# Tensor-queue order of score matmuls and output transposes in the decoder body, and the GpSimd pacing of the bias add in the cross-attention loop

A Trainium2 kernel in raw Bass, reviewed for correctness before it was run.

## The reference

~~~python
import numpy as np
import jax
import jax.numpy as jnp
def _softmax(x, axis=-1):
    return jax.nn.softmax(x, axis=axis)
def _gelu(x):
    return jax.nn.gelu(x, approximate=True)
def _silu(x):
    return jax.nn.silu(x)
def _sigmoid(x):
    return jax.nn.sigmoid(x)
def _layernorm(x, axis=-1, eps=1e-05):
    m = jnp.mean(x, axis=axis, keepdims=True)
    v = jnp.var(x, axis=axis, keepdims=True)
    return (x - m) / jnp.sqrt(v + eps)
def _scatter_add(tgt, idx, src, axis=0):
    return tgt.at[idx].add(src)
def _segment_sum(src, seg, n):
    return jax.ops.segment_sum(src, seg, n)
kernel_name = 'mk_decoder_postln_d1_seqx_r4_3601ca'
def setup_inputs(seed: int=0):
    np.random.seed(seed)
    _w = jnp.asarray
    def _rec_inputs():
        import jax
        import jax.numpy as jnp
        _rk = jax.random.key(seed)
        x = -0.0003929 + 0.9999 * jax.random.normal(jax.random.fold_in(_rk, 1), (16, 256, 256), jnp.float32)
        _lenS = 256 - jax.random.randint(jax.random.fold_in(_rk, 7), (16,), 0, max(1, 256 // 4) + 1, jnp.int32)
        _lenS2 = 120 - jax.random.randint(jax.random.fold_in(_rk, 8), (16,), 0, max(1, 120 // 4) + 1, jnp.int32)
        _ctx_768P = jax.random.normal(jax.random.fold_in(_rk, 11), (16, 16, 192), jnp.float32)
        _ctx_768c = jax.random.dirichlet(jax.random.fold_in(_rk, 511), 0.3 * jnp.ones((16,), jnp.float32), (16, 120))
        _ctx_768t = jnp.einsum('bsk,bkd->bsd', _ctx_768c, _ctx_768P)
        _ctx_768t = _ctx_768t * jax.lax.rsqrt(jnp.mean(jnp.square(_ctx_768t)) + 1e-12) * 0.953939
        ctx_768 = -0.00055796 + 0.999787 * (_ctx_768t + 0.3 * jax.random.normal(jax.random.fold_in(_rk, 611), (16, 120, 192), jnp.float32))
        return (x, ctx_768)
    x, ctx_768 = _rec_inputs()
    def _L0_attn_setup():
        import math
        import jax, jax.numpy as jnp
        import numpy as np
        L, D, H, F = (4, 256, 16, 1024)
        HD = D // H
        EPS = 1e-05
        def get_alibi_slopes(num_heads):
            closest = 2 ** math.floor(math.log2(num_heads))
            base = 2 ** (-2 ** (-(math.log2(closest) - 3)))
            slopes = base ** np.arange(1, closest + 1)
            if closest != num_heads:
                extra_base = 2 ** (-2 ** (-(math.log2(2 * closest) - 3)))
                extra = extra_base ** np.arange(1, 2 * (num_heads - closest) + 1, 2)
                slopes = np.concatenate([slopes, extra])
            return jnp.asarray(slopes, dtype=jnp.float32)
        def build_mask(num_heads, T):
            pos = jnp.arange(T)
            dist = pos[None, :] - pos[:, None]
            alibi = get_alibi_slopes(num_heads)[:, None, None] * dist[None]
            causal = jnp.where(dist > 0, -jnp.inf, 0.0).astype(jnp.float32)
            return causal[None] + alibi
        def layer_norm(x, w, b):
            mu = jnp.mean(x, axis=-1, keepdims=True)
            var = jnp.mean(jnp.square(x - mu), axis=-1, keepdims=True)
            return (x - mu) * jax.lax.rsqrt(var + EPS) * w + b
        def mha(x, mask, Wi, bi, Wo, bo):
            B, T, _ = x.shape
            qkv = x @ Wi.T + bi
            q, k, v = jnp.split(qkv, 3, axis=-1)
            q = q.reshape(B, T, H, HD).transpose(0, 2, 1, 3)
            k = k.reshape(B, T, H, HD).transpose(0, 2, 1, 3)
            v = v.reshape(B, T, H, HD).transpose(0, 2, 1, 3)
            scores = jnp.einsum('bhqd,bhkd->bhqk', q, k) / math.sqrt(HD)
            scores = scores + mask[None]
            attn = jax.nn.softmax(scores, axis=-1)
            out = jnp.einsum('bhqk,bhkd->bhqd', attn, v)
            out = out.transpose(0, 2, 1, 3).reshape(B, T, D)
            return out @ Wo.T + bo
        key = jax.random.key(seed)
        ks = jax.random.split(key, 13)
        s = 0.02
        inp = {'x': jax.random.normal(ks[0], (2, 512, D), dtype=jnp.float32), 'in_proj_w': jax.random.normal(ks[1], (L, 3 * D, D), dtype=jnp.float32) * s, 'in_proj_b': jnp.zeros((L, 3 * D), dtype=jnp.float32), 'out_proj_w': jax.random.normal(ks[2], (L, D, D), dtype=jnp.float32) * s, 'out_proj_b': jnp.zeros((L, D), dtype=jnp.float32), 'ffn1_w': jax.random.normal(ks[3], (L, F, D), dtype=jnp.float32) * s, 'ffn1_b': jnp.zeros((L, F), dtype=jnp.float32), 'ffn2_w': jax.random.normal(ks[4], (L, D, F), dtype=jnp.float32) * s, 'ffn2_b': jnp.zeros((L, D), dtype=jnp.float32), 'ln1_w': jnp.ones((L, D), dtype=jnp.float32), 'ln1_b': jnp.zeros((L, D), dtype=jnp.float32), 'ln2_w': jnp.ones((L, D), dtype=jnp.float32), 'ln2_b': jnp.zeros((L, D), dtype=jnp.float32), 'final_w': jnp.ones((D,), dtype=jnp.float32), 'final_b': jnp.zeros((D,), dtype=jnp.float32)}
        return inp
    _L0_attn_all = _L0_attn_setup()
    _L0_attn_in = {k: v for k, v in _L0_attn_all.items() if k in ('in_proj_w', 'in_proj_b', 'out_proj_w', 'out_proj_b', 'ffn1_w', 'ffn1_b', 'ffn2_w', 'ffn2_b', 'ln1_w', 'ln1_b', 'ln2_w', 'ln2_b', 'final_w', 'final_b')}
    del _L0_attn_all
    def _L0_xattn_setup():
        import jax, jax.numpy as jnp
        import numpy as np
        IMAGE_DIM = 256
        TEXT_DIM = 192
        NUM_HEADS = 16
        HEAD_DIM = IMAGE_DIM // NUM_HEADS
        key = jax.random.key(seed)
        ks = jax.random.split(key, 14)
        B, N, M = (4, 1024, 128)
        s_img = 1.0 / np.sqrt(IMAGE_DIM)
        s_txt = 1.0 / np.sqrt(TEXT_DIM)
        s_ff = 1.0 / np.sqrt(2 * IMAGE_DIM)
        return {'x': jax.random.normal(ks[0], (B, N, IMAGE_DIM), jnp.float32), 'y': jax.random.normal(ks[1], (B, M, TEXT_DIM), jnp.float32), 'Wq': jax.random.normal(ks[2], (IMAGE_DIM, IMAGE_DIM), jnp.float32) * s_img, 'bq': jax.random.normal(ks[3], (IMAGE_DIM,), jnp.float32) * s_img, 'Wk': jax.random.normal(ks[4], (TEXT_DIM, IMAGE_DIM), jnp.float32) * s_txt, 'bk': jax.random.normal(ks[5], (IMAGE_DIM,), jnp.float32) * s_txt, 'Wv': jax.random.normal(ks[6], (TEXT_DIM, IMAGE_DIM), jnp.float32) * s_txt, 'bv': jax.random.normal(ks[7], (IMAGE_DIM,), jnp.float32) * s_txt, 'W1': jax.random.normal(ks[8], (IMAGE_DIM, 2 * IMAGE_DIM), jnp.float32) * s_img, 'b1': jax.random.normal(ks[9], (2 * IMAGE_DIM,), jnp.float32) * s_img, 'W2': jax.random.normal(ks[10], (2 * IMAGE_DIM, IMAGE_DIM), jnp.float32) * s_ff, 'b2': jax.random.normal(ks[11], (IMAGE_DIM,), jnp.float32) * s_ff}
    _L0_xattn_all = _L0_xattn_setup()
    _L0_xattn_in = {k: v for k, v in _L0_xattn_all.items() if k in ('Wq', 'bq', 'Wk', 'bk', 'Wv', 'bv', 'W1', 'b1', 'W2', 'b2')}
    del _L0_xattn_all
    def _L0_ffn_setup():
        import jax, jax.numpy as jnp
        import numpy as np
        from jax import lax
        D = 256
        H = 1024
        E = 8
        TOPK = 2
        key = jax.random.key(seed)
        ks = jax.random.split(key, 7)
        s = 0.02
        return {'x': jax.random.normal(ks[0], (2, 512, D), dtype=jnp.float32), 'W1': jax.random.normal(ks[1], (E, D, H), dtype=jnp.float32) * s, 'b1': jnp.zeros((E, H), dtype=jnp.float32), 'W2': jax.random.normal(ks[2], (E, H, D), dtype=jnp.float32) * s, 'b2': jnp.zeros((E, D), dtype=jnp.float32), 'Wr': jax.random.normal(ks[3], (D, E), dtype=jnp.float32) * s, 'br': jnp.zeros((E,), dtype=jnp.float32)}
    _L0_ffn_all = _L0_ffn_setup()
    _L0_ffn_in = {k: v for k, v in _L0_ffn_all.items() if k in ('W1', 'b1', 'W2', 'b2', 'Wr', 'br')}
    del _L0_ffn_all
    return {'x': x, 'ctx_768': ctx_768, 'L0_attn_in_proj_w': _L0_attn_in['in_proj_w'], 'L0_attn_in_proj_b': _L0_attn_in['in_proj_b'], 'L0_attn_out_proj_w': _L0_attn_in['out_proj_w'], 'L0_attn_out_proj_b': _L0_attn_in['out_proj_b'], 'L0_attn_ffn1_w': _L0_attn_in['ffn1_w'], 'L0_attn_ffn1_b': _L0_attn_in['ffn1_b'], 'L0_attn_ffn2_w': _L0_attn_in['ffn2_w'], 'L0_attn_ffn2_b': _L0_attn_in['ffn2_b'], 'L0_attn_ln1_w': _L0_attn_in['ln1_w'], 'L0_attn_ln1_b': _L0_attn_in['ln1_b'], 'L0_attn_ln2_w': _L0_attn_in['ln2_w'], 'L0_attn_ln2_b': _L0_attn_in['ln2_b'], 'L0_attn_final_w': _L0_attn_in['final_w'], 'L0_attn_final_b': _L0_attn_in['final_b'], 'L0_xattn_Wq': _L0_xattn_in['Wq'], 'L0_xattn_bq': _L0_xattn_in['bq'], 'L0_xattn_Wk': _L0_xattn_in['Wk'], 'L0_xattn_bk': _L0_xattn_in['bk'], 'L0_xattn_Wv': _L0_xattn_in['Wv'], 'L0_xattn_bv': _L0_xattn_in['bv'], 'L0_xattn_W1': _L0_xattn_in['W1'], 'L0_xattn_b1': _L0_xattn_in['b1'], 'L0_xattn_W2': _L0_xattn_in['W2'], 'L0_xattn_b2': _L0_xattn_in['b2'], 'L0_ffn_W1': _L0_ffn_in['W1'], 'L0_ffn_b1': _L0_ffn_in['b1'], 'L0_ffn_W2': _L0_ffn_in['W2'], 'L0_ffn_b2': _L0_ffn_in['b2'], 'L0_ffn_Wr': _L0_ffn_in['Wr'], 'L0_ffn_br': _L0_ffn_in['br']}
def reference(x, ctx_768, L0_attn_in_proj_w, L0_attn_in_proj_b, L0_attn_out_proj_w, L0_attn_out_proj_b, L0_attn_ffn1_w, L0_attn_ffn1_b, L0_attn_ffn2_w, L0_attn_ffn2_b, L0_attn_ln1_w, L0_attn_ln1_b, L0_attn_ln2_w, L0_attn_ln2_b, L0_attn_final_w, L0_attn_final_b, L0_xattn_Wq, L0_xattn_bq, L0_xattn_Wk, L0_xattn_bk, L0_xattn_Wv, L0_xattn_bv, L0_xattn_W1, L0_xattn_b1, L0_xattn_W2, L0_xattn_b2, L0_ffn_W1, L0_ffn_b1, L0_ffn_W2, L0_ffn_b2, L0_ffn_Wr, L0_ffn_br):
    import jax
    import jax.numpy as jnp
    def _L0_attn_ref(x, in_proj_w, in_proj_b, out_proj_w, out_proj_b, ffn1_w, ffn1_b, ffn2_w, ffn2_b, ln1_w, ln1_b, ln2_w, ln2_b, final_w, final_b):
        import math
        import jax, jax.numpy as jnp
        import numpy as np
        L, D, H, F = (4, 256, 16, 1024)
        HD = D // H
        EPS = 1e-05
        def get_alibi_slopes(num_heads):
            closest = 2 ** math.floor(math.log2(num_heads))
            base = 2 ** (-2 ** (-(math.log2(closest) - 3)))
            slopes = base ** np.arange(1, closest + 1)
            if closest != num_heads:
                extra_base = 2 ** (-2 ** (-(math.log2(2 * closest) - 3)))
                extra = extra_base ** np.arange(1, 2 * (num_heads - closest) + 1, 2)
                slopes = np.concatenate([slopes, extra])
            return jnp.asarray(slopes, dtype=jnp.float32)
        def build_mask(num_heads, T):
            pos = jnp.arange(T)
            dist = pos[None, :] - pos[:, None]
            alibi = get_alibi_slopes(num_heads)[:, None, None] * dist[None]
            causal = jnp.where(dist > 0, -jnp.inf, 0.0).astype(jnp.float32)
            return causal[None] + alibi
        def layer_norm(x, w, b):
            mu = jnp.mean(x, axis=-1, keepdims=True)
            var = jnp.mean(jnp.square(x - mu), axis=-1, keepdims=True)
            return (x - mu) * jax.lax.rsqrt(var + EPS) * w + b
        def mha(x, mask, Wi, bi, Wo, bo):
            B, T, _ = x.shape
            qkv = x @ Wi.T + bi
            q, k, v = jnp.split(qkv, 3, axis=-1)
            q = q.reshape(B, T, H, HD).transpose(0, 2, 1, 3)
            k = k.reshape(B, T, H, HD).transpose(0, 2, 1, 3)
            v = v.reshape(B, T, H, HD).transpose(0, 2, 1, 3)
            scores = jnp.einsum('bhqd,bhkd->bhqk', q, k) / math.sqrt(HD)
            scores = scores + mask[None]
            attn = jax.nn.softmax(scores, axis=-1)
            out = jnp.einsum('bhqk,bhkd->bhqd', attn, v)
            out = out.transpose(0, 2, 1, 3).reshape(B, T, D)
            return out @ Wo.T + bo
        T = x.shape[1]
        mask = build_mask(H, T)
        for i in range(L):
            xn = layer_norm(x, ln1_w[i], ln1_b[i])
            x = x + mha(xn, mask, in_proj_w[i], in_proj_b[i], out_proj_w[i], out_proj_b[i])
            xn = layer_norm(x, ln2_w[i], ln2_b[i])
            h = jax.nn.gelu(xn @ ffn1_w[i].T + ffn1_b[i], approximate=False)
            x = x + (h @ ffn2_w[i].T + ffn2_b[i])
        return layer_norm(x, final_w, final_b)
    def _L0_xattn_ref(x, y, Wq, bq, Wk, bk, Wv, bv, W1, b1, W2, b2):
        import jax, jax.numpy as jnp
        import numpy as np
        IMAGE_DIM = 256
        TEXT_DIM = 192
        NUM_HEADS = 16
        HEAD_DIM = IMAGE_DIM // NUM_HEADS
        B, N, _ = x.shape
        M = y.shape[1]
        q = (x @ Wq + bq).reshape(B, N, NUM_HEADS, HEAD_DIM)
        k = (y @ Wk + bk).reshape(B, M, NUM_HEADS, HEAD_DIM)
        v = (y @ Wv + bv).reshape(B, M, NUM_HEADS, HEAD_DIM)
        scale = 1.0 / np.sqrt(HEAD_DIM)
        scores = jnp.einsum('bnhd,bmhd->bhnm', q, k) * scale
        attn = jax.nn.softmax(scores, axis=-1)
        out = jnp.einsum('bhnm,bmhd->bnhd', attn, v).reshape(B, N, IMAGE_DIM)
        h = jax.nn.relu(out @ W1 + b1)
        return h @ W2 + b2
    def _L0_ffn_ref(x, W1, b1, W2, b2, Wr, br):
        import jax, jax.numpy as jnp
        import numpy as np
        from jax import lax
        D = 256
        H = 1024
        E = 8
        TOPK = 2
        B, S, _ = x.shape
        xf = x.reshape(-1, D)
        logits = xf @ Wr + br
        topv, _ = lax.top_k(logits, TOPK)
        thresh = topv[:, TOPK - 1:TOPK]
        masked = jnp.where(logits >= thresh, logits, -jnp.inf)
        weights = jax.nn.softmax(masked, axis=-1)
        h = jax.nn.gelu(jnp.einsum('td,edh->eth', xf, W1) + b1[:, None, :], approximate=False)
        expert_out = jnp.einsum('eth,ehd->etd', h, W2) + b2[:, None, :]
        out = jnp.einsum('etd,te->td', expert_out, weights)
        return out.reshape(B, S, D)
    x = _layernorm(x + _L0_attn_ref(x, L0_attn_in_proj_w, L0_attn_in_proj_b, L0_attn_out_proj_w, L0_attn_out_proj_b, L0_attn_ffn1_w, L0_attn_ffn1_b, L0_attn_ffn2_w, L0_attn_ffn2_b, L0_attn_ln1_w, L0_attn_ln1_b, L0_attn_ln2_w, L0_attn_ln2_b, L0_attn_final_w, L0_attn_final_b), axis=-1)
    x = _layernorm(x + _L0_xattn_ref(x, ctx_768, L0_xattn_Wq, L0_xattn_bq, L0_xattn_Wk, L0_xattn_bk, L0_xattn_Wv, L0_xattn_bv, L0_xattn_W1, L0_xattn_b1, L0_xattn_W2, L0_xattn_b2), axis=-1)
    x = _layernorm(x + _L0_ffn_ref(x, L0_ffn_W1, L0_ffn_b1, L0_ffn_W2, L0_ffn_b2, L0_ffn_Wr, L0_ffn_br), axis=-1)
    return x
_drawn_inputs = setup_inputs
def setup_inputs(seed=0):
    import zlib
    import numpy as np
    out = dict(_drawn_inputs(seed))
    spreads = {'L0_attn_in_proj_b': (0.0, 0.1),
     'L0_attn_out_proj_b': (0.0, 0.1),
     'L0_attn_ffn1_b': (0.0, 0.1),
     'L0_attn_ffn2_b': (0.0, 0.1),
     'L0_attn_ln1_w': (1.0, 0.6),
     'L0_attn_ln1_b': (0.0, 0.603),
     'L0_attn_ln2_w': (1.0, 0.6),
     'L0_attn_ln2_b': (0.0, 0.519),
     'L0_attn_final_w': (1.0, 0.2),
     'L0_attn_final_b': (0.0, 0.1),
     'L0_ffn_b1': (0.0, 0.318),
     'L0_ffn_b2': (0.0, 0.1),
     'L0_ffn_br': (0.0, 0.1)}
    factors = {'L0_xattn_bq': 4.662, 'L0_xattn_bk': 8.0}
    for name, (base, spread) in spreads.items():
        noise = np.random.default_rng([zlib.crc32(name.encode()), seed]).standard_normal(out[name].shape)
        drawn = base * np.exp(spread * noise) if base else spread * noise
        out[name] = jnp.asarray(drawn.astype(out[name].dtype))
    for name, factor in factors.items():
        out[name] = (out[name] * factor).astype(out[name].dtype)
    return out
~~~

## The kernel before

This version passed the check below.

Parts that the change does not touch are left out, as marked.

~~~python
from contextlib import ExitStack
import concourse.bass as bass
from concourse import mybir
ALU = mybir.AluOpType
ACT = mybir.ActivationFunctionType
AX = mybir.AxisListType
F32 = mybir.dt.float32
F16 = mybir.dt.float16
BF16 = mybir.dt.bfloat16
P = 128
D = 256
KD = D // P
B, T = 16, 256
N_TOK = B * T
GT = 512
NG = N_TOK // GT
TT = GT // P
GB = GT // T
L = 4
H, HD = 16, 16
F = 1024
KF = F // P
C = 4
S, E_CTX = 120, 192
F2 = 512
KF2 = F2 // P
E = 8
EPS = 1e-5
WS = 64.0
R_MAX = 63
# ... lines 31 to 46 left out
def wait(engine, count, n, k=None):
    if n >= 0 and count.upto(n, k) > count.start:
        engine.wait_ge(count.sem, count.upto(n, k))
def split_matmuls(pe, out, stat, mov, tiles, hold_open=False):
    last = None
    for k in range(tiles):
        for n, (a, b) in enumerate(((0, 0), (0, 1), (1, 0))):
            last = pe.matmul(out, stat(a, k), mov(b, k), start=(k == 0 and n == 0),
                             stop=(k == tiles - 1 and n == 2))
    return last
NEWTON = 3
NORM_STEPS = 2 * TT + 3 + 3 * NEWTON
# ... lines 59 to 117 left out
class CrossStart:
    LAG = 5
    NORMS = 3
    SPLITS = ((0, 3 * KD * D), (3 * KD * D, 3 * KD * D + KD * F2), (3 * KD * D + KD * F2, 3 * KD * D + 2 * KD * F2 + KD * E))
    def __init__(self, sb, sem, shared, dram):
# ... lines 123 to 148 left out
        self.rooted = sig("rooted", n + 3 + 3 * NEWTON)
        self.zf, self.mix, self.z1 = sig("zf", TT), sig("mix", 3), sig("z1", TT)
    def load_constants(self, sp):
        sp.dma_start(self.rows[:, :], self.dram["cross_rows"].partition_broadcast(P)).then_inc(self.s_const, 16)
# ... lines 153 to 181 left out
    def joint_root(self, dve, n):
        stats, mean_var, var, square, slope, half, root, rooted = (
            self.stats, self.mean_var, self.var, self.square, self.slope, self.half, self.root, self.rooted)
        for i, g in enumerate((n, n - 1, n - self.LAG)):
            if 0 <= g < NG:
                dve.wait_ge(self.stats_in[i].sem, self.stats_in[i].after(g))
# ... lines 188 to 219 left out
    def first_scaled(self, dve, n):
        dve.wait_ge(self.z1.sem, self.z1.after(n - 1))
        self.scale_tiles(dve, 0, n, self.x_tiles(n), lambda t: self.z[0][:, t:t + 1, :], self.zf)
    def sum_stats(self, dve, n):
        dve.wait_ge(self.mix.sem, self.mix.after(n))
        self.tile_stats(dve, 1, lambda t: self.z[0][:, t, :])
    def sum_scaled(self, dve, n):
        self.scale_tiles(dve, 1, n + 1, lambda t: self.z[0][:, t, :], lambda t: self.z[1][:, t, :], self.z1)
    def outputs_high(self, act):
        self.weights_high(act, 2)
# ... lines 230 to 240 left out
def decoder(nc, sb, sem, psum, shared, dram):
    x, ident, ident16, QS, KS, VS = (shared[k] for k in ("x", "ident", "ident16", "QS", "KS", "VS"))
    W, M, SC, O = psum["W"], psum["M"], psum["S"], psum["O"]
    start = shared["start"]
    END_OF = L * NG - 1
    CH = 512
    PARTS = {"qkv": range(0, 3), "o": range(3, 4), "f1": range(4, 8), "f2": range(8, 12)}
    NCH = 12
    assert KD * (3 * D + D + F) + KF * D == CH * NCH and KD * 3 * D == 3 * CH and KD * F == 4 * CH
    NRAW = 4
    w_raw = [shared["stage"].rearrange("p k n -> p (k n)")[:, i * CH:(i + 1) * CH] for i in range(NRAW)]
# ... lines 252 to 261 left out
    AHEAD_COLS = 8
    qbias = sb("qbias", [P, 2], F32)
    COL = {"qkb": 0, "ln1w": 4, "ln1b": 6, "ln2w": 8, "ln2b": 10, "f1b": 12}
    HALF = P // 2
# ... lines 266 to 269 left out
    QK = shared["QK"]
# ... lines 271 to 280 left out
    ahead_in, qb_ready, row_in, back_in = sig("ahead_in", 1, 16), sig("qb_ready", 1), \
        [sig(f"row_in{i}", 1, 16) for i in range(2)], sig("back_in", 1, 16)
    ln1_steps, z1 = sig("ln1_steps", NORM_STEPS), sig("z1", TT)
    T1_ps, xh1, xf1, xl1 = sig("T1_ps", KD), sig("xh1", KD), sig("xf1", KD), sig("xl1", KD)
    V_ps, v_f = sig("V_ps", 2), sig("v_f", 2)
    QK_ps, qk_h, qk_f, qk_l = sig("QK_ps", 4), sig("qk_h", 4), sig("qk_f", 4), sig("qk_l", 4)
    heads_in = [sig(f"heads_in{m}", 6, 16) for m in range(2)]
    ST = 3
# ... lines 289 to 301 left out
    shared["spent"] = {"H_ps": H_ps, "h_f": h_f, "h_h": h_h, "h_l": h_l[0], "Y_ps": Y_ps, "y_x": y_x, "xo": xo,
                       "xf1": xf1, "xh1": xh1, "xl1": xl1, "xl2": xl2, "xf2": xf2, "z1": z1, "z2": z2}
    R = len(W)
    READERS = {
# ... lines 306 to 309 left out
    ROUND = {"T1": 1, "QK": 1, "MT0": 1, "MT1": 1, "V": 0, "MT2": 0, "MT3": 0, "OS": -1, "OT": -1, "OP": -1,
# ... lines 311 to 321 left out
    PRE, HEAD, SECOND = tiles_of(True, False, False, False), tiles_of(True, True, False, False), \
        tiles_of(True, True, True, False)
    STEADY, LAST = tiles_of(True, True, True, True), tiles_of(False, True, True, True)
    TAIL, END = tiles_of(False, False, True, True), tiles_of(False, False, False, True)
    BEFORE = {id(PRE): [], id(HEAD): [PRE], id(SECOND): [HEAD], id(STEADY): [SECOND, STEADY],
# ... lines 327 to 475 left out
    def _(pe):
# ... lines 477 to 508 left out
        def unit_columns(r, s):
            times = 2 if s < 2 else 4
            return ident_b[64 * r:64 * r + HALF, :].unsqueeze(1).to_broadcast([HALF, times, HALF])
        def row_scores(n, c, s):
            if c % 2 == 0 and s == 0:
                pe.wait_ge(heads_in[c // 2].sem, heads_in[c // 2].after(n))
            pe.wait_ge(mx_in.sem, mx_in.after(n, ST * c + s))
            for i, b in ((0, s), (1, s)) if s < 2 else ((0, 0), (0, 1), (1, 0), (1, 1)):
                q, keys, at = (b * T + P, T, i * T) if s < 2 else (b * T, P, i * T + b * P)
                for r in range(2):
                    pe.matmul(M[:, r * GT + at:r * GT + at + keys], QS[64 * r:64 * r + R_MAX, 2 * c + i, q:q + P],
                              KS[64 * r:64 * r + R_MAX, 2 * c + i, b * T:b * T + keys], start=at == 0, stop=False)
            for half in range(2):
                for r in range(2):
                    last = pe.matmul(diagonals(M, r, s, P, half), mask_q[64 * r:64 * r + HALF, half, :],
                                     unit_columns(r, s), start=False, stop=half == 1)
            last.then_inc(M_ps.sem, 1)
        def key_scores(n, c, s):
            if s == 0:
                pe.wait_ge(m_in[c % 2].sem, m_in[c % 2].after(n, c // 2 + 1))
            pe.wait_ge(p_in.sem, p_in.after(n, ST * c + s))
            for i, b in ((0, s), (1, s)) if s < 2 else ((0, 0), (0, 1), (1, 0), (1, 1)):
                k, queries, at = (b * T, T, i * T) if s < 2 else (b * T + P, P, i * T + b * P)
                for r in range(2):
                    last = pe.matmul(SC[:, r * GT + at:r * GT + at + queries],
                                     KS[64 * r:64 * r + R_MAX + 1, 2 * c + i, k:k + P],
                                     QS[64 * r:64 * r + R_MAX + 1, 2 * c + i, k:k + queries], start=True, stop=True)
            last.then_inc(S_ps.sem, 1)
        def turn_maxima(kind, body_n, n, c):
            bank = free_tile(pe, kind, body_n, "MT", c)
            pe.wait_ge(mx_in.sem, mx_in.after(n, ST * (c + 1)))
            pe.matmul(bank[0:C * TT, 0:P], mx[c % 2].rearrange("p h t -> p (h t)"), ident16[:, :], start=True, stop=True)\
              .then_inc(MT_ps.sem, 1)
        def attend(n, c):
            if c == 0:
                pe.wait_ge(v_f.sem, v_f.after(n))
            pe.wait_ge(past.sem, past.after(n, ST * (c + 1)))
            pe.wait_ge(o_in.sem, o_in.after(n, c))
            probs = PR[c % 2]
            for b in range(GB):
                for u in range(C):
                    at = (u % 2) * GT + (u // 2) * T
                    pe.matmul(O[32 * u:32 * u + 32, b * T:(b + 1) * T], VS[:, 2 * b, C * c + u, :],
                              probs[:, b, at:at + T], start=True, stop=False)
                for u in range(C):
                    at = (u % 2) * GT + (u // 2) * T + b * P
                    last = pe.matmul(O[32 * u:32 * u + 32, b * T + P:(b + 1) * T], VS[:, 2 * b + 1, C * c + u, :],
                                     probs[:, 2, at:at + P], start=False, stop=True)
            last.then_inc(O_ps.sem, 1)
        def turn_outputs(kind, n, t):
            bank = free_tile(pe, kind, n, "OS", t)
            if t == 0:
                pe.wait_ge(o_in.sem, o_in.after(n - 1))
            for c in range(C):
                last = pe.transpose(bank[:, c * P:(c + 1) * P], OTs[:, c, t * P:(t + 1) * P], ident[:, :])
            last.then_inc(OS_ps.sem, 1)
        def attended(kind, n, k):
            bank = free_tile(pe, kind, n, "OP", k, ((oh, -1), (ol, -1)))
            for u in range(2):
                t = 2 * k + u
                last = split_matmuls(pe, bank[:, u * D:(u + 1) * D], lambda h, kk: oT[h][:, kk, t * P:(t + 1) * P],
                                     lambda h, kk: views["o"][h][:, kk, :], KD)
            last.then_inc(OP_ps.sem, 1)
        def hidden(kind, n, m):
            bank = free_tile(pe, kind, n, "H", m)
            if m == 0:
                pe.wait_ge(xh2.sem, xh2.after(n - 1))
                pe.wait_ge(xl2.sem, xl2.after(n - 1))
            split_matmuls(pe, bank[:, :], lambda h, kk: views["f1"][h][:, kk, m * P:(m + 1) * P],
                          lambda h, kk: xT[1][h][:, kk, :], KD).then_inc(H_ps.sem, 1)
        def shrunk(kind, n, t):
            bank = free_tile(pe, kind, n, "Y", t)
            if t == 0:
                pe.wait_ge(h_h.sem, h_h.after(n - 2))
                for s in h_l:
                    pe.wait_ge(s.sem, s.after(n - 2))
            split_matmuls(pe, bank[:, 0:D], lambda h, kk: hT[h][:, kk, t * P:(t + 1) * P],
                          lambda h, kk: views["f2"][h][:, kk, :], KF).then_inc(Y_ps.sem, 1)
        def body(kind, n, g, swap, l, ahead, front, back, tail):
            if kind is PRE:
                pe.wait_ge(s_rows, 16 * 2)
                pe.wait_ge(s_masks, 1)
            if kind is HEAD:
                pe.wait_ge(s_init, 1)
            if front:
                key_scores(n, 0, 0)
                row_scores(n, 2, 0)
                values(kind, n, 0)
            if back:
                turn_outputs(kind, n, 0)
                turn_outputs(kind, n, 1)
                turn_outputs(kind, n, 2)
            if front:
                key_scores(n, 0, 1)
                row_scores(n, 2, 1)
            if back:
                turn_outputs(kind, n, 3)
            if front:
                values(kind, n, 1)
            if back:
                pe.wait_ge(on_in.sem, on_in.after(n - 1))
                turn(kind, n, "OT", 0, OT_ps, On)
            if ahead:
                pe.wait_ge(z1.sem, z1.after(n + 1))
                turn(kind, n, "T1", 0, T1_ps, z[0])
            if front:
                key_scores(n, 0, 2)
                row_scores(n, 2, 2)
            if back:
                turn(kind, n, "OT", 1, OT_ps, On)
            if tail:
                shrunk(kind, n, 0)
            if front:
                row_scores(n, 3, 0)
                key_scores(n, 1, 0)
            if ahead:
                turn(kind, n, "T1", 1, T1_ps, z[0])
            if back:
                if swap == 3:
                    part_ready("o", l)
                attended(kind, n, 0)
            if front:
                turn_maxima(kind, n, n, 2)
                attend(n, 0)
                key_scores(n, 1, 1)
                row_scores(n, 3, 1)
            if back:
                attended(kind, n, 1)
            if ahead:
                if swap == 1:
                    part_ready("qkv", l)
                queries_keys(kind, n, 0)
                queries_keys(kind, n, 1)
            if front:
                key_scores(n, 1, 2)
                row_scores(n, 3, 2)
            if ahead:
                queries_keys(kind, n, 2)
            if tail:
                shrunk(kind, n, 1)
            if front:
                key_scores(n, 2, 0)
                turn_maxima(kind, n, n, 3)
                attend(n, 1)
                key_scores(n, 2, 1)
            if tail:
                shrunk(kind, n, 2)
            if back:
                pe.wait_ge(z2.sem, z2.after(n - 1))
                turn(kind, n, "T2", 0, T2_ps, z[1])
            if ahead:
                row_scores(n + 1, 0, 0)
            if front:
                key_scores(n, 2, 2)
            if back:
                turn(kind, n, "T2", 1, T2_ps, z[1])
            if ahead:
                queries_keys(kind, n, 3)
            if front:
                key_scores(n, 3, 0)
            if ahead:
                row_scores(n + 1, 0, 1)
            if tail:
                shrunk(kind, n, 3)
            if front:
                key_scores(n, 3, 1)
            if ahead:
                row_scores(n + 1, 0, 2)
            if front:
                attend(n, 2)
                key_scores(n, 3, 2)
            if ahead:
                row_scores(n + 1, 1, 0)
            if back:
                if swap == 3:
                    part_ready("f1", l)
                hidden(kind, n, 0)
                hidden(kind, n, 1)
            if ahead:
                row_scores(n + 1, 1, 1)
            if back:
                hidden(kind, n, 2)
                hidden(kind, n, 3)
            if ahead:
                row_scores(n + 1, 1, 2)
                turn_maxima(kind, n, n + 1, 0)
            if back:
# ... lines 696 to 914 left out
    def _(dve):
        for s in (w_lo, qb_ready, ln1_steps, z1, xl1, mx_in, rd_in, on_in, ol, xo, ln2_steps, z2, xl2, y_x, h_l[1],
                  *start.stats_in, start.rooted, start.zf, start.z1):
            dve.sem_inc(s.sem, s.credit())
        dve.wait_ge(value_cols_in, 16)
# ... lines 920 to 935 left out
        def norm1(n, g):
            dve.wait_ge(T1_ps.sem, T1_ps.after(n - 1))
            layer_norm(dve, lambda t: x[:, bass.ds(g * TT + t, 1), :], lambda t: z[0][:, t:t + 1, :], norm_buf[0],
                       ln1_steps.sem, lambda k: ln1_steps.after(n, k), z1.sem)
        def low(i, n, k, high, full, done):
            dve.wait_ge(high.sem, high.after(n, k + 1))
# ... lines 942 to 992 left out
        def body(kind, n, g, swap, l, ahead, front, back, tail):
# ... lines 994 to 1065 left out
            if ahead:
                maxima(n + 1, 1, 0)
                maxima(n + 1, 1, 1)
                maxima(n + 1, 1, 2)
                if not (kind is STEADY and isinstance(n, int) and n + 2 >= L * NG):
                    if kind is PRE:
                        dve.wait_ge(s_x, 16)
# ... lines 1073 to 1098 left out
    def _(pool):
# ... lines 1100 to 1126 left out
        def body(kind, n, g, swap, l, ahead, front, back, tail):
# ... lines 1128 to 1147 left out
            if front:
                if swap == 2:
                    pool.wait_ge(row_in[0].sem, row_in[0].after(l))
                pool.wait_ge(z1.sem, z1.after(n))
                add_row(g, 0, xb1)
                past_only(n, 3, 0)
# ... lines 1154 to 1172 left out
def cross(nc, sb, sem, psum, shared, dram):
    x, ident, ident16, QS, KS, VS = (shared[k] for k in ("x", "ident", "ident16", "QS", "KS", "VS"))
    W, M, SC, O = psum["W"], psum["M"], psum["S"], psum["O"]
# ... lines 1176 to 1197 left out
    x0_in, ctx_in = start.x0_in, start.ctx_in
    zf, mix, z1, z1b = start.zf, start.mix, start.z1, sig("z1b", 1)
    T1_ps, xh1, xl1 = sig("T1_ps", KD), sig("xh1", KD), sig("xl1", KD)
    ctx_h, ctx_l = sig("ctx_h", 1), sig("ctx_l", 1)
# ... lines 1202 to 1205 left out
    CH = GB
    CS = 4 * S
# ... lines 1208 to 1218 left out
    A = first_weight_blocks(shared)
    A_ORDER = (2, 1, 4, 7, 5, 6, 3)
# ... lines 1221 to 1225 left out
    R = len(W)
    READERS = {"T1": [(xh1, 1), (xl1, 1)], "V": [(v_f, GB)], "QK": [(qk_f, 1), (qk_h, 1)], "MT": [(mrow_in, 1)],
# ... lines 1228 to 1231 left out
    BODIES = range(-4, NG + 3)
    ORDER = (
# ... lines 1234 to 1238 left out
    TILES = [(stage, n + off, k) for n in BODIES for stage, off, k in ORDER if has(n + off)]
    AT = {tile: i for i, tile in enumerate(TILES)}
# ... lines 1241 to 1316 left out
    def _(pe):
# ... lines 1318 to 1326 left out
        def turn_sum(n, k):
            bank = free_tile(pe, "T1", n, k)
            pe.wait_ge(z1.sem, z1.after(n))
            turn(bank, lambda t: z[1][:, t, :], k).then_inc(T1_ps.sem, 1)
        def turn_normed(n, k):
# ... lines 1332 to 1334 left out
        def turn_last(n, k):
            bank = free_tile(pe, "T2", n, k)
            pe.wait_ge(z2.sem, z2.after(n))
            turn(bank, lambda t: x[:, n * TT + t, :], k).then_inc(T2_ps.sem, 1)
        def row_scores(n, c, b):
            if c % 2 == 0 and b == 0:
                pe.wait_ge(heads_in[c // 2].sem, heads_in[c // 2].after(n))
            pe.wait_ge(mx_in.sem, mx_in.after(n, CH * c + b))
# ... lines 1343 to 1385 left out
        def queries_keys(n, m):
# ... lines 1387 to 1390 left out
            split_matmuls(pe, bank[:, 0:width],
                          lambda h, k: views[side][h][:, k, (m // 2) * P:(m // 2 + 1) * P],
                          lambda h, k: src[h][:, k, :], KD).then_inc(QK_ps.sem, 1)
        def turn_outputs(n, t):
            bank = free_tile(pe, "OS", n, t)
            if t == 0:
# ... lines 1397 to 1407 left out
        def outputs(n, k):
            bank = free_tile(pe, "Y", n, k)
            if n == 0 and k == 0:
                pe.wait_ge(s_w_hi, 3)
                pe.wait_ge(s_w_lo, 3)
# ... lines 1413 to 1428 left out
        for n in BODIES:
            if has(n - 1):
                attend(n - 1, 3)
            if has(n):
                row_scores(n, 1, 0)
            if has(n - 2):
                outputs(n - 2, 1)
            if has(n - 1):
                turn_outputs(n - 1, 0)
            if has(n + 1):
                turn_sum(n + 1, 0)
            if has(n):
                row_scores(n, 1, 1)
                key_scores(n, 0, 0)
            if has(n - 3):
# ... lines 1444 to 1446 left out
            if has(n - 1):
                turn_outputs(n - 1, 1)
            if has(n):
                key_scores(n, 0, 1)
                row_scores(n, 2, 0)
            if has(n - 1):
                turn_outputs(n - 1, 2)
                turn_outputs(n - 1, 3)
            if has(n):
                values(n)
                row_scores(n, 2, 1)
            if has(n + 1):
                turn_sum(n + 1, 1)
# ... lines 1460 to 1462 left out
            if has(n):
                key_scores(n, 1, 0)
                row_scores(n, 3, 0)
                attend(n, 0)
                turn_maxima(n, 2)
# ... lines 1468 to 1473 left out
            if has(n):
                row_scores(n, 3, 1)
            if has(n - 1):
                hidden(n - 1, 1)
# ... lines 1478 to 1489 left out
            if has(n + 1):
                queries_keys(n + 1, 3)
                row_scores(n + 1, 0, 0)
            if has(n):
                key_scores(n, 3, 0)
# ... lines 1495 to 1498 left out
            if has(n + 1):
                row_scores(n + 1, 0, 1)
            if has(n):
                key_scores(n, 3, 1)
# ... lines 1503 to 1693 left out
    def _(dve):
# ... lines 1695 to 1736 left out
        def last_scaled(n):
            start.scale_tiles(dve, 2, n + start.LAG, start.x_tiles(n), start.x_tiles(n), z2)
        def last_low(n, k):
            dve.wait_ge(xf2.sem, xf2.after(n, k + 1))
# ... lines 1741 to 1785 left out
        for n in BODIES:
# ... lines 1787 to 1790 left out
            if has(n - 3):
                last_low(n - 3, 0)
            if has(n + 2) and n + 2 > 1:
                start.first_scaled(dve, n + 2)
            if has(n - 3):
# ... lines 1796 to 1804 left out
            if n == NG + 1:
                first_weights_sum(7)
                first_weights_sum(5)
            if has(n + 3) and n + 3 > 2:
                start.first_stats(dve, n + 3)
            if has(n):
# ... lines 1811 to 1825 left out
            if has(n - 1):
                outputs(n - 1, 2)
                outputs(n - 1, 3)
            if has(n):
                maxima(n, 2, 1)
            if has(n + 1):
                sum_low(n + 1, 1)
            if has(n - 1):
                outputs_low(n - 1, 0)
                outputs_low(n - 1, 1)
            if has(n):
                maxima(n, 3, 0)
            if has(n - 2):
                last_stats(n - 2)
            if has(n + 2) and n + 2 > 0:
                start.sum_stats(dve, n + 2)
            if has(n):
                maxima(n, 3, 1)
            if 1 < n + 3 < NG + start.LAG:
                start.joint_root(dve, n + 3)
            if has(n - 2):
                last_scaled(n - 2)
            if has(n + 2) and n + 2 > 0:
                sum_scaled(n + 2)
            if has(n + 1):
                maxima(n + 1, 0, 0)
            if n == 0:
                start.outputs_low(dve)
            if has(n - 3):
                router_weights(n - 3)
    @block.gpsimd
    def _(pool):
        for s in (ctx_l, qk_l, h_l, z1b):
            pool.sem_inc(s.sem, s.credit())
        pool.wait_ge(s_const, 16 * 3)
        def add_bias(n):
            pool.wait_ge(z1.sem, z1.after(n))
            pool.tensor_tensor(x[:, bass.ds(n * TT, TT), :], z[1][:, :, :], row["b2"].unsqueeze(1)
                               .to_broadcast([P, TT, D]), ALU.add).then_inc(z1b.sem, 1)
        def context_low(n):
            pool.wait_ge(ctx_h.sem, ctx_h.after(n))
            pool.tensor_tensor(ctx[n % 2][1][:, :, :], ctx32[:, :, :], ctx[n % 2][0][:, :, :], ALU.subtract)\
                .then_inc(ctx_l.sem, 1)
        def hidden_low(n, m):
            pool.wait_ge(h_h.sem, h_h.after(n, m + 1))
            pool.wait_ge(h_f.sem, h_f.after(n, m + 1))
            if m == 0:
                pool.wait_ge(Y_ps.sem, Y_ps.after(n - 1))
            pool.tensor_tensor(hT[1][:, m, :], h32[:, m, :], hT[0][:, m, :], ALU.subtract).then_inc(h_l.sem, 1)
        def first_pair_sum(p):
            if p == 5:
                pool.wait_ge(O_ps.sem, O_ps.after(NG - 1))
                pool.wait_ge(shared["first_x"], 16)
            wait(pool, x_sum, 0, X_SUM[p] - 1)
            if p == 6:
                wait(pool, x_lo[1], 0, 1)
            if p == 4:
                wait(pool, x_lo[0], 0, 2)
            pair_sum(pool, B, p).then_inc(x_sum.sem, 1)
        def first_pair_low(p):
            wait(pool, x_hi, 0, X_AT[p])
            pool.tensor_tensor(xB[1][:, p - 1, :], B[p], xB[0][:, p - 1, :], ALU.subtract)\
                .then_inc(x_lo[0 if p in X_LOW[0] else 1].sem, 1)
        def query_key_low(n, m):
            pool.wait_ge(qk_h.sem, qk_h.after(n, m + 1))
            pool.wait_ge(qk_f.sem, qk_f.after(n, m + 1))
            if m % 2 == 0:
                pool.wait_ge(heads_in[m // 2].sem, heads_in[m // 2].after(n - 1))
            width = GT if m % 2 == 0 else GB * S
            pool.tensor_tensor(QK[1][:, m, 0:width], qk32[:, m % 2, 0:width], QK[0][:, m, 0:width],
                               ALU.subtract).then_inc(qk_l.sem, 1)
        for n in BODIES:
            if has(n) and n > 1:
                start.add_first(pool, n, 0)
            if has(n) and n > 1:
                start.add_first(pool, n, 1)
                start.add_first(pool, n, 2)
            if n == NG + 2:
                first_pair_sum(5)
                first_pair_sum(7)
            if has(n - 3):
                hidden_low(n - 3, 0)
            if has(n - 1):
                query_key_low(n - 1, 0)
                query_key_low(n - 1, 1)
            if has(n - 1) and n + 1 < NG + start.LAG:
                pool.wait_ge(start.rooted.sem, start.rooted.after(n + 1))
            if has(n - 1):
                add_bias(n - 1)
            if has(n - 3):
                hidden_low(n - 3, 1)
                hidden_low(n - 3, 2)
                hidden_low(n - 3, 3)
            if n == NG + 2:
                for p in (3, 1, 2):
                    first_pair_low(p)
                first_pair_sum(6)
                first_pair_sum(4)
                for p in (5, 7, 6, 4):
                    first_pair_low(p)
            if has(n - 1):
                query_key_low(n - 1, 2)
                query_key_low(n - 1, 3)
            if has(n):
                context_low(n)
    block_ctx.close()
def expert_raw(shared, i):
    return shared["PR"][i].rearrange("p s n -> p (s n)")[:, 0:KD * F]
QUARTER = F // 2
assert QUARTER == GT
def blocks_of(at):
    return {(k, c): at[:, k, c * QUARTER:(c + 1) * QUARTER] for k in range(KD) for c in range(2)}
PRODUCTS = 7
def first_weight_blocks(shared):
    own = blocks_of(expert_raw(shared, 0).rearrange("p (k n) -> p k n", k=KD))
    s3 = shared["PR"][0].rearrange("p s n -> p (s n)")[:, KD * F:KD * F + QUARTER]
    return {1: own[0, 0], 2: own[1, 0], 4: own[1, 1], 5: own[0, 1], 6: own[0, 0], 3: own[1, 0], 7: s3}
def first_weight_sum(engine, A, p):
    out, a, b, op = {7: (A[7], A[1], A[5], ALU.subtract), 5: (A[5], A[5], A[4], ALU.add),
                     6: (A[6], A[5], A[1], ALU.subtract), 3: (A[3], A[2], A[6], ALU.subtract)}[p]
    return engine.tensor_tensor(out, a, b, op)
X_ORDER = (1, 2, 5, 3, 7, 6, 4)
X_AT = {p: i + 1 for i, p in enumerate(X_ORDER)}
X_SUM = {5: 1, 7: 2, 6: 3, 4: 4}
X_LOW = ((1, 2, 5), (3, 7, 6, 4))
def pair_blocks(shared):
    own = blocks_of(shared["stage"])
    t1 = shared["PR"][0].rearrange("p s n -> p (s n)")[:, KD * F + QUARTER:KD * F + 2 * QUARTER]
    return {1: own[0, 0], 2: own[1, 0], 3: own[1, 1], 5: t1, 7: own[0, 1], 6: own[1, 1], 4: own[1, 0]}
def pair_sum(engine, B, p):
    out, a, b = {5: (B[5], B[7], B[1]), 7: (B[7], B[3], B[7]), 6: (B[6], B[3], B[5]), 4: (B[4], B[2], B[6])}[p]
    return engine.tensor_tensor(out, a, b, ALU.subtract)
def first_pair_half(shared, h):
    at = shared["spare"][:, :].bitcast(F16)[:, h * PRODUCTS * GT:(h + 1) * PRODUCTS * GT]
    return at.rearrange("p (i n) -> p i n", i=PRODUCTS)
def expert_half(shared, h):
    at = (shared["QS"], shared["KS"])[h].rearrange("p j n -> p (j n)")[:, 0:PRODUCTS * QUARTER]
    return at.rearrange("p (i n) -> p i n", i=PRODUCTS)
def experts(nc, sb, sem, banks, shared, dram, out):
    x, weight, weight_ws = shared["x"], shared["expert_weight"], shared["expert_weight_ws"]
    HB, YB = banks[0:4], banks[4:8]
    NP, NI = NG // 2, KF // 2
    ROUNDS = E * NP * NI
    PT = 2 * TT
    w1 = [[expert_half(shared, h) for h in range(2)], [sb(f"e_w1_{h}", [P, PRODUCTS, QUARTER], F16) for h in range(2)]]
    w2_even = shared["VS16"].rearrange("p (h k n) -> p h k n", h=2, k=KF)
    w2 = [[w2_even[:, h] for h in range(2)], [sb(f"e_w2_{h}", [P, KF, D], F16) for h in range(2)]]
    w2_raw = expert_raw(shared, 1).rearrange("p (k n) -> p k n", k=KF)
    A = first_weight_blocks(shared)
    stage = shared["stage"]
    B = pair_blocks(shared)
    own_x = [sb(f"e_xB{h}", [P, NP - 1, PRODUCTS, GT], F16) for h in range(2)]
    xB = [[first_pair_half(shared, h), *(own_x[h][:, p] for p in range(NP - 1))] for h in range(2)]
    b1 = sb("e_b1", [P, E, KF], F32)
    b2 = [sb(f"e_b2_{i}", [P, 1, D], F32) for i in range(2)]
    PLACE = ((0, 0), (1, 1), (0, 1), (1, 0))
    h32 = [sb(f"e_h32_{i}", [P, 4, GT], F32) for i in range(2)]
    common = sb("e_common", [P, GT], F32)
    scaled = sb("e_scaled", [P, D], F32)
    hT = [[sb(f"e_hT{i}_{h}", [P, 2, 2 * GT], F16) for h in range(2)] for i in range(2)]
    z = stage.rearrange("p k (a d) -> p (k a) d", d=D)
    stats, mean_var = sb("e_stats", [P, PT, 6], F32), sb("e_mean_var", [P, PT, 2], F32)
    var, square, slope = (sb(f"e_{name}", [P, PT], F32) for name in ("var", "square", "slope"))
    half_bits = sb("e_half_bits", [P, PT], mybir.dt.int32)
    root = [sb(f"e_root{i}", [P, PT], F32) for i in range(2)]
    shift = sb("e_shift", [P, PT], F32)
    def count(name, per, unit=1, of=None):
        return Count(None if of else sem("e_" + name), per, unit, shared["spent"][of] if of else None)
    s_b1, b2_in = sem("e_b1_in"), [count(f"b2_in{i}", 1, 16) for i in range(2)]
    raw_in = [count(f"raw_in{i}", 1, 16) for i in range(2)]
    w_sum, w1_hi, w1_lo = count("w_sum", 4), count("w1_hi", PRODUCTS), count("w1_lo", PRODUCTS)
# ... lines 1997 to 2003 left out
    NORM = 2 * PT + 3 + 3 * NEWTON + 1
    steps, z_in, z_out = count("steps", NORM), [count(None, TT, of=f"z{i + 1}") for i in range(2)], count("z_out", 2, 16)
    P_ORDER = (1, 2, 6, 7, 5, 3, 4)
    P_AT = {p: i + 1 for i, p in enumerate(P_ORDER)}
    SUM_OF = {2: 1, 6: 2, 7: 3, 5: 5, 3: 6, 4: 7}
    BLOCK_SUM = (1, 5, 6, 7)
    def bank_of(r, p):
        return HB[(r * PRODUCTS + P_AT[p] - 1) % len(HB)]
    T_ORDER = tuple(range(TT, PT)) + tuple(range(TT))
    A_ORDER = (2, 1, 4, 5, 6, 3, 7)
    A_AT = {p: i + 1 for i, p in enumerate(A_ORDER)}
    A_SUM = {7: 1, 5: 2, 6: 3, 3: 4}
# ... lines 2016 to 2064 left out
    def _(pe):
        def product(r, p):
            e, pair, i = place(r)
            if e == 0 and i == 0:
                of = 0 if p in X_LOW[0] else 1
                wait(pe, x_lo[of], pair - 1, X_LOW[of].index(p) + 1)
            if i == 0 and pair == 0:
                if e > 0:
                    wait(pe, w1_lo, e - 1, A_AT[p])
# ... lines 2074 to 2085 left out
        def outputs(r, u):
# ... lines 2087 to 2090 left out
            if i == 0:
                wait(pe, y_x, r // NI - 1, (u | 1) + 1)
                if u == 0 and pair == 0:
                    if e > 0:
                        wait(pe, w2_lo, e - 1)
# ... lines 2096 to 2099 left out
            for f in range(2):
                for n, (a, b) in enumerate(((0, 0), (0, 1), (1, 0))):
                    last = pe.matmul(y_bank(tile), hT[r % 2][a][:, f, tile * P:(tile + 1) * P],
                                     w2[e % 2][b][:, i + f * NI, :], start=i == f == n == 0 and u % 2 == 0,
                                     stop=i == NI - 1 and f == 1 and n == 2 and u % 2 == 1)
            if i == NI - 1 and u % 2 == 1:
                last.then_inc(Y_ps.sem, 1)
        for r in range(ROUNDS):
# ... lines 2108 to 2123 left out
    def _(act):
# ... lines 2125 to 2161 left out
        for r in range(ROUNDS):
# ... lines 2163 to 2165 left out
            high(r, 0)
            if e == 0 and pair < NP - 1:
                for p in ((), (1, 2), (5, 3), (7, 6, 4))[i]:
                    x_high(pair + 1, p)
            if e < E - 1:
                for p in {5: (2, 1), 9: (4,), 13: (5, 6), 14: (3, 7)}.get(r % (NP * NI), ()):
                    weights_high(e + 1, p)
                for j in {14: (0,), 15: (1, 2, 3)}.get(r % (NP * NI), ()):
                    second_weights_high(e + 1, j)
            if e == E - 1 and pair > 0 and i == 3:
                for tile in range(TT):
                    scale(pair - 1, tile)
# ... lines 2178 to 2183 left out
    def _(dve):
# ... lines 2185 to 2281 left out
        for r in range(ROUNDS):
# ... lines 2283 to 2305 left out
            for u in ((), (0, 1, 2), (3, 4, 5), (6, 7))[i] if e < E - 1 else ():
                bias(r // NI, u)
            if e == 0 and pair < NP - 1:
                for p in ((), (), (3,), (7, 6, 4))[i]:
                    x_low(pair + 1, p)
            if e < E - 1:
                s = r % (NP * NI)
                for what, p in {5: ((weights_sum, 7), (weights_low, 2), (weights_low, 1)),
# ... lines 2314 to 2317 left out
                    what(e + 1, p)
            if e == E - 1 and pair > 0:
                if i == 1:
                    norm_stats_of(pair - 1, range(PT))
# ... lines 2322 to 2337 left out
    def _(pool):
# ... lines 2339 to 2370 left out
        for r in range(ROUNDS):
            e, pair, i = place(r)
            splits = e == 0 and pair < NP - 1
            for p in ((), (), (5, 7), (6, 4))[i] if splits else ():
                x_sums(pair + 1, p)
# ... lines 2376 to 2383 left out
def build(nc, dram, out):
    with ExitStack() as ctx:
        def sem(name):
            return ctx.enter_context(nc.semaphore(name))
        def sb(name, shape, dt):
            return ctx.enter_context(nc.sbuf_tensor(name, shape, dt))
        M, SC = (ctx.enter_context(nc.psum_tensor(name, [P, 2 * GT], F32)) for name in ("maxima_pair", "scores_pair"))
        rest = [ctx.enter_context(nc.psum_tensor(f"bank{i}", [P, GT], F32)) for i in range(4)]
# ... lines 2392 to 2405 left out
        dram = {**dram, "xT_f32": nc.dram_tensor("xT_f32", (P, KD, N_TOK), F32, kind="Internal").ap()}
        with ExitStack() as att:
            def sa(name, shape, dt):
                return att.enter_context(nc.sbuf_tensor(name, shape, dt))
# ... lines 2410 to 2423 left out
            with ExitStack() as own:
                decoder(nc, lambda *a: own.enter_context(nc.sbuf_tensor(*a)), sem, psum, shared, dram)
            with ExitStack() as own:
                cross(nc, lambda *a: own.enter_context(nc.sbuf_tensor(*a)), sem, psum, shared, dram)
        with ExitStack() as own:
            experts(nc, lambda *a: own.enter_context(nc.sbuf_tensor(*a)), sem, banks, shared, dram, out)
# ... lines 2430 to 2488 left out
def kernel(**inputs):
# ... lines 2490 to 2494 left out
    for name, a in {**laid_out(inputs), **constants()}.items():
        a = np.ascontiguousarray(a)
        arrays[f"in_{name}"] = a
        dram[name] = nc.dram_tensor(f"in_{name}", a.shape, mybir.dt.from_np(a.dtype), kind="ExternalInput").ap()
    out = nc.dram_tensor("out", (B, T, D), F32, kind="ExternalOutput").ap()
# ... lines 2500 to 2503 left out
~~~

## The change

In the decoder body, the Tensor engine now issues `key_scores(n, 0, 1)` ahead of the third output transpose and puts `turn_outputs(…, 3)` ahead of `row_scores(n, 2, 1)`. Scores for the softmax therefore start sooner, and the four transposes finish together. In the cross-attention loop, GpSimd holds its bias add until the Vector engine has finished the next group's scaled tiles, so the two engines do not compete for SBUF ports in that stretch. The last group has no successor and keeps the old wait on `start.rooted`.

~~~diff
--- before.py
+++ after.py
@@ -596,15 +596,15 @@
                 values(kind, n, 0)
             if back:
                 turn_outputs(kind, n, 0)
                 turn_outputs(kind, n, 1)
+            if front:
+                key_scores(n, 0, 1)
+            if back:
                 turn_outputs(kind, n, 2)
-            if front:
-                key_scores(n, 0, 1)
+                turn_outputs(kind, n, 3)
+            if front:
                 row_scores(n, 2, 1)
-            if back:
-                turn_outputs(kind, n, 3)
-            if front:
                 values(kind, n, 1)
             if back:
                 pe.wait_ge(on_in.sem, on_in.after(n - 1))
                 turn(kind, n, "OT", 0, OT_ps, On)
@@ -1907,9 +1907,11 @@
                 hidden_low(n - 3, 0)
             if has(n - 1):
                 query_key_low(n - 1, 0)
                 query_key_low(n - 1, 1)
-            if has(n - 1) and n + 1 < NG + start.LAG:
+            if has(n - 1) and has(n):
+                pool.wait_ge(z1.sem, z1.after(n))
+            elif has(n - 1):
                 pool.wait_ge(start.rooted.sem, start.rooted.after(n + 1))
             if has(n - 1):
                 add_bias(n - 1)
             if has(n - 3):
~~~

## The check

The check is the build for the chip, then a run in the instruction-level simulator with its race detector on. The run must end, and the outputs must be finite and agree with the reference within bounds. The ways it can end:

A. it passes
B. a data race: two accesses to the same memory (SBUF, PSUM or DRAM) that nothing orders, a PSUM bank conflict among them
C. a semaphore race: a wait that different increments can meet, or an increment or clear that is not ordered with a wait and can change what the wait sees
D. deadlock or hang: instructions wait on each other for ever, whether the build finds the cycle, the simulator stops, or the run times out
E. NaN or inf turns up in an output or on the way
F. wrong values: finite, but they differ from the reference by more than the check allows
G. a read of memory that was never written or still holds another tile's data, or an access out of bounds
H. the build refuses the kernel: no space, an operand or instruction that the hardware rules do not allow, or a check of the builder such as low-precision accumulation
I. the chip stops the program with an error

## The review, before the run

**1. `z[1]` and the new Pool wait (highest risk).**

`add_bias(n)` waits `z1.after(n)`, reads `z[1][:, :, :]`, writes x for group n, and increments `z1b`. The PE's `turn_sum(n, k)` waits the same `z1.after(n)` and reads `z[1][:, t, :]`. So `z1.after(n)` means that all four tiles of group n stand in `z[1]`.

The writer is `sum_scaled`, whose destination is `lambda t: self.z[1][:, t, :]`. No group index appears in it, so `z[1]` is a single buffer. Group n overwrites group n-1.

Aligning the loops:
- Pool trip n runs `query_key_low(n - 1, …)`, while PE body p runs `queries_keys(p + 1, …)`. Pool trip n therefore pairs with PE and DVE body n-2.
- DVE body d = n-2 runs `start.joint_root(dve, n + 3)`, which is root n+1 in Pool numbering. It then runs `last_scaled`, then `sum_scaled(n + 2)`, which is group n in Pool numbering.

The old wait, `start.rooted.after(n + 1)`, is satisfied just before `sum_scaled` of group n. Pool then reads `z[1]` of group n-1, and DVE must hold its overwrite until that read is done. The local `sum_scaled` wrapper is not shown. The earlier version passed with the race detector on, though, so something on DVE after that root must wait for `add_bias(n - 1)`. `z1b` is the obvious semaphore.

The new wait is `pool.wait_ge(z1.sem, z1.after(n))`, placed before `add_bias(n - 1)`. It asks for group n in `z[1]` before group n-1 has been read.

With numbers, on the first trip where both conditions hold, n = 1:
- Pool needs `z1` at its base + 8 before `add_bias(0)`. Group 0 has given base + 4.
- The other four increments come from `sum_scaled(1)` in DVE body -1.
- `sum_scaled(1)` may not overwrite `z[1]` until `add_bias(0)` has read it.
- `add_bias(0)` stands behind the new wait in Pool's in-order queue.

Pool waits for DVE and DVE waits for Pool. PE then stops at `turn_sum(1, 0)`, and everything after it stops too.

If DVE had no such wait, `add_bias(0)` would read group 1's rows. That would be wrong values, and the old version would have raced. No reading of the visible code makes the new wait harmless.

**2. The `elif` branch.** It is reached only when `has(n)` is false, at n = NG, and keeps the old wait. The old bound `n + 1 < NG + start.LAG` was true for every n with `has(n - 1)`, so dropping it changes nothing.

**3. Decoder PE order, W banks.** The rotating tiles come in the same order as before: V0, OS0, OS1, OS2, OS3, V1. `key_scores` writes SC and `row_scores` writes M, and neither takes a W bank. The `free_tile` numbering is unchanged.

**4. Decoder PE order, waits.** `turn_outputs(…, 3)` now precedes `row_scores(n, 2, 1)`. With four spare banks, one of them apparently O, W looks like three, so OS3 reuses OS0's bank and needs its reader. That reader appears to be DVE. If DVE takes `maxima(n, 2, 1)` before it consumes OS0, this is a second cycle. The DVE order is not shown, so this stays open, and it would also be a hang.

`key_scores(n, 0, 1)` moves earlier by one transpose and depends on `p_in`. Its position relative to `row_scores(n, 2, 1)` is unchanged.

**5. Counts.** No increment is added or removed, and each semaphore's increments keep their own order. No new semaphore race appears.

**6. Shapes, dtypes, uninitialised reads, numerics.** No operand, slice or dtype changes, and accumulation flags within M, SC and O are untouched.

**Least trusted place:** `pool.wait_ge(z1.sem, z1.after(n))` in front of `add_bias(n - 1)`.

Chances: A 4%, B 2%, C 1%, D 89%, E 0.5%, F 2.5%, G 0.5%, H 0.5%, I 0%.

Forecast: D.

## The result

The version deadlocked.

~~~text
DeadlockException: Deadlock detected!
simulate(): machine quiescent with 21 timeline(s) still parked — deadlock:
  core 0 I-33605: parked on SemWait { wait: SyncWait { sync_type: semaphore, id: 202, ant_name: Some("c_mrow_in"), wait_mode: sem_ge_imm, wait_value: Some(5), wait_reg: None }, receive_overhead_ns: 0 }
  core 0 I-33971: parked on DeviceAcquire { device: Engine { engine: PE, component: WAIT_STAGE }, role: OTHER, parts: DeviceParts { mask: 65535, mode: 0 } }
  core 0 I-33971: parked on SemWait { wait: SyncWait { sync_type: semaphore, id: 200, ant_name: Some("c_mx_in"), wait_mode: sem_ge_imm, wait_value: Some(9), wait_reg: None }, receive_overhead_ns: 29 }
  core 0 I-33972: parked on DeviceAcquire { device: Engine { engine: PE, component: WAIT_STAGE }, role: OTHER, parts: DeviceParts { mask: 65535, mode: 0 } }
  core 0 I-33973: parked on DeviceAcquire { device: Engine { engine: PE, component: WAIT_STAGE }, role: OTHER, parts: DeviceParts { mask: 65535, mode: 0 } }
  core 0 I-33974: parked on DeviceAcquire { device: Engine { engine: PE, component: WAIT_STAGE }, role: OTHER, parts: DeviceParts { mask: 65535, mode: 0 } }
  core 0 I-33975: parked on DeviceAcquire { device: Engine { engine: PE, component: WAIT_STAGE }, role: OTHER, parts: DeviceParts { mask: 65535, mode: 0 } }
  core 0 I-33976: parked on DeviceAcquire { device: Engine { engine: PE, component: WAIT_STAGE }, role: OTHER, parts: DeviceParts { mask: 65535, mode: 0 } }
  core 0 I-33977: parked on DeviceAcquire { device: Engine { engine: PE, component: WAIT_STAGE }, role: OTHER, parts: DeviceParts { mask: 65535, mode: 0 } }
  core 0 I-33978: parked on DeviceAcquire { device: Engine { engine: PE, component: WAIT_STAGE }, role: OTHER, parts: DeviceParts { mask: 65535, mode: 0 } }
  core 0 I-37189: parked on SemWait { wait: SyncWait { sync_type: semaphore, id: 201, ant_name: Some("c_MT_ps"), wait_mode: sem_ge_imm, wait_value: Some(5), wait_reg: None }, receive_overhead_ns: 4 }
  core 0 I-38171: parked on SemWait { wait: SyncWait { sync_type: semaphore, id: 185, ant_name: Some("c_z1b"), wait_mode: sem_ge_imm, wait_value: Some(2), wait_reg: None }, receive_overhead_ns: 11 }
  core 0 I-39482: parked on SemWait { wait: SyncWait { sync_type: semaphore, id: 119, ant_name: Some("c_z1"), wait_mode: sem_ge_imm, wait_value: Some(12), wait_reg: None }, receive_overhead_ns: 8 }
  Core 0: DVE waits for PL, PL waits for DVE.
[cut]
~~~

## The repair

A later version passed the same check. Against the failing version:

~~~diff
--- before.py
+++ after.py
@@ -1893,33 +1893,34 @@
                 pool.wait_ge(heads_in[m // 2].sem, heads_in[m // 2].after(n - 1))
             width = GT if m % 2 == 0 else GB * S
             pool.tensor_tensor(QK[1][:, m, 0:width], qk32[:, m % 2, 0:width], QK[0][:, m, 0:width],
                                ALU.subtract).then_inc(qk_l.sem, 1)
         for n in BODIES:
             if has(n) and n > 1:
                 start.add_first(pool, n, 0)
             if has(n) and n > 1:
                 start.add_first(pool, n, 1)
+            if has(n - 1):
+                add_bias(n - 1)
+            if has(n) and n > 1:
                 start.add_first(pool, n, 2)
             if n == NG + 2:
                 first_pair_sum(5)
                 first_pair_sum(7)
             if has(n - 3):
                 hidden_low(n - 3, 0)
             if has(n - 1):
                 query_key_low(n - 1, 0)
                 query_key_low(n - 1, 1)
             if has(n - 1) and has(n):
                 pool.wait_ge(z1.sem, z1.after(n))
             elif has(n - 1):
                 pool.wait_ge(start.rooted.sem, start.rooted.after(n + 1))
-            if has(n - 1):
-                add_bias(n - 1)
             if has(n - 3):
                 hidden_low(n - 3, 1)
                 hidden_low(n - 3, 2)
                 hidden_low(n - 3, 3)
             if n == NG + 2:
                 for p in (3, 1, 2):
                     first_pair_low(p)
                 first_pair_sum(6)
                 first_pair_sum(4)
~~~

## Which parts matter

Each of these was run through the same check:

- only the part of the repair at lines 1902 to 1902 (from `start.add_first(pool, n, 2)`) of the failing version: failed with a data race ("RaceCondition: Single-core race (core 0) / WRITE(x) without proper synchronization with prior op WRITE(x) which is Pool instruction #996, but this WRITE is only synchronized with Pool instructions through #995. / Prior Instruction I-39735 :  PL TensorTensor wait:S[c_z1]>=36 out=[dt.float32@x_set+7168:[[8192, 128], [1, 1024]]] in=[dt.float32@z1_set:[[1024, 128], [1, 1024]], dt.float32@c_rows_set+512:[[776, 128], [0, 4], [1, 256]]] op=AluOpType.add  update:S[c_z1b]++1")
- only the part of the repair at lines 1915 to 1916 (from `if has(n - 1):`) of the failing version: deadlocked, as before

## Why

The fault is in GpSimd's loop in `cross`. The change put `pool.wait_ge(z1.sem, z1.after(n))` in front of `add_bias(n - 1)`. That wait asks for group n in `z[1]` before GpSimd has read group n-1 out of it. `z[1]` holds one group only: `sum_scaled` writes `self.z[1][:, t, :]`, with no group index.

The wait values come out of the text. The first part run prints a bias add with `out=[dt.float32@x_set+7168` and `wait:S[c_z1]>=36`. 7168 is 28 tiles of 256, so it is group 7 of eight. `z1` rises by TT = 4 per group, so `z1.after(n)` is 4(n + 2), with 4 of that as credit. The parked `c_z1` wait of 12 is therefore `z1.after(1)`.

Only trip n = 1 of the Pool loop can park there. In trip 2 the new wait would ask for 16 before `add_bias(1)` asked for 12. In code order, trip 1 runs `query_key_low(0, 0)`, `query_key_low(0, 1)`, the new wait for 12, then `add_bias(0)`.

On the Vector engine, body -1 runs `start.joint_root(dve, 2)` and later `sum_scaled(1)`, which makes the four increments from 8 to 12. The tool shows a wait on `c_z1b` for 2, and, apart from the credit that GpSimd gives at the start, only `add_bias` increments `z1b` in the code shown. If `z1b` starts with a credit of one, 2 means `add_bias(0)` is done.

So GpSimd, in front of `add_bias(0)`, waits for `sum_scaled(1)`. The Vector engine, in front of that write, waits for `add_bias(0)`. The tool says the same: "DVE waits for PL, PL waits for DVE."

The other semaphore waits shown are followers. `maxima(n + 1, 0, 0)` stands behind `sum_scaled(n + 2)` in the Vector body. If `mx_in` carries a credit of eight, the Tensor engine's wait for 9 is `row_scores(0, 0, 1)`, which needs that maximum. The `c_MT_ps` and `c_mrow_in` waits fit as stages behind it.

The old wait made no cycle. In trip 1 it asked for `rooted.after(2)`, which the Vector engine reaches in body -1 before `sum_scaled(1)`.

The repair calls `add_bias(n - 1)` before `start.add_first(pool, n, 2)` and deletes the later call. In trip 1 GpSimd now needs only `z1` at 8, does the add and raises `z1b`. The Vector engine overwrites `z[1]`, and the new wait for 12 is met afterwards. The guard on `z[1]` stays in force, so this is a cure. The repeated `if has(n) and n > 1:` only keeps `add_first`'s condition.

The two parts are one move. The insertion alone calls `add_bias` twice, and the detector reports a write of x that is not ordered after a bias add of group 7. If the race was reported during simulation, that run had passed the old stopping point. The deletion alone leaves nothing to raise `z1b` beyond its credit, and it deadlocked.

The decoder reordering has nothing to do with it: the repair leaves it in place and the later version passed.

Not settled: the body of the Vector engine's local `sum_scaled`, where the `z1b` wait presumably stands, is left out. Nor does the race message as printed name the later write of x, or show why group 7 and not an earlier one was reported. Going back to the old `rooted` wait in every trip, with the decoder change kept, was not run.

## On a chip

It would hang on a chip too: each engine waits for a semaphore that only an instruction queued behind the other engine's wait can raise. The Trainium skill's page "Debugging Trainium Hangs" lists an unsatisfiable set of semaphore waits as a cause of hangs, and an execute that outlives its limit ends in a timeout; the cycle itself rests on the code and the tool message.

## The review in hindsight

The review was right, and the deciding step was to see that `lambda t: self.z[1][:, t, :]` has no group index. From that, and from the earlier version's pass with the race detector on, it inferred a hold by `z1b` on the overwrite, without seeing the wrapper, and counted trip n = 1: base + 8 needed, base + 4 given. The tool's waits of 12 on `c_z1` and 2 on `c_z1b` match.

One detail was off: "PE then stops at `turn_sum(1, 0)`". That call is in Tensor body 0. The tool has the Tensor engine parked on `c_mx_in` for 9, which fits `row_scores(0, 0, 1)` in body -1. The printed Vector loop, with `maxima(n + 1, 0, 0)` directly after `sum_scaled(n + 2)`, already placed that stop earlier.

The second suspicion, a cycle in the decoder through OS3 and `maxima(n, 2, 1)`, was left open for lack of the Vector order. The repaired version keeps that reordering and passed.

## What to carry to other kernels

When a wait is added only to pace an engine, ask what its producer must see first, and check whether that comes from an instruction behind the new wait in the same queue. With a single-buffered tile whose overwrite is held for a read, a wait for the next group's write in the reader's queue must stand after that queue's last read of this group. Count it out for the first trip with the real semaphore values, credits included. If the read is moved ahead of the wait, remove the old call together with adding the new one: each half alone failed here.
